# A change to a kernel

A Trainium2 kernel in raw Bass. Each change is traced through the code before it is run; then its result is given, and at the end why.

## The inputs

The reference program's inputs, by name, type and shape:

~~~text
L0_attn_x: float32 [8, 512, 128]
L0_attn_W_DKV: float32 [128, 32]
L0_attn_W_UK: float32 [32, 128]
L0_attn_W_UV: float32 [32, 128]
L0_attn_W_UQ: float32 [128, 128]
L0_attn_W_O: float32 [128, 128]
L0_ffn_w_gate: float32 [352, 128]
L0_ffn_w_up: float32 [352, 128]
L0_ffn_w_down: float32 [128, 352]
L1_attn_qkv_w: float32 [384, 128]
L1_attn_qkv_b: float32 [384]
L1_attn_out_w: float32 [128, 128]
L1_attn_out_b: float32 [128]
L1_attn_decay_alpha: float32 [16]
L1_ffn_Wg: float32 [128, 32]
L1_ffn_W1: float32 [32, 128, 128]
L1_ffn_b1: float32 [32, 128]
L1_ffn_W2: float32 [32, 128, 128]
L1_ffn_b2: float32 [32, 128]
~~~

## The kernel

This version passes the check below. Parts that the changes do not touch are left out, as marked.

~~~python
from contextlib import ExitStack
import numpy as np
import concourse.bass as bass
from concourse import mybir
F32 = mybir.dt.float32
BF16 = mybir.dt.bfloat16
I32 = mybir.dt.int32
ALU = mybir.AluOpType
ACT = mybir.ActivationFunctionType
AX = mybir.AxisListType.X
P = 128
D = 128
SEQS = 8
T = 512
NT = T // P
TILES = SEQS * NT
HEADS = 16
HD = D // HEADS
LATENT = 32
FF = 352
FFC = 3
BLK = 16
EXPERTS = 32
SLOT_TILES = 96
HALF = HEADS // 2
PAIRS = HALF // 2
GROUP = 4
STEP_GROUPS = 3
LAYER_HALVES = 2 * SEQS
HALVES = 2 * LAYER_HALVES
STEPS = HALVES + 2
SCATTER_STEPS = range(LAYER_HALVES + 4, LAYER_HALVES + 8)
EXPERT_STEPS = range(LAYER_HALVES + 8, LAYER_HALVES + 16)
assert SLOT_TILES == STEP_GROUPS * GROUP * len(EXPERT_STEPS)
ROW = D + 1
NO_TOKEN = 2 * TILES * P
EPS = 1e-5
SCALE = float(1.0 / np.sqrt(np.float32(HD)))
Q_PARTS = (0, 0, 0, 1, 1, 2)
K_PARTS = (0, 1, 2, 0, 1, 0)
PRODUCT_ROWS = len(Q_PARTS) * HD
BIAS_ROWS = 2 * 2 * 3
MAX_ROW = PRODUCT_ROWS + BIAS_ROWS
ROWS = MAX_ROW + 3
A_ROWS = MAX_ROW
HEAD_ROWS = 64
assert ROWS <= HEAD_ROWS
NEG = -1e30
ROUND = 1.5 * 2.0 ** 23
# ... lines 50 to 52 left out
        a = [(i, [2 * p, 2 * p + 1]) for p in range(PAIRS) for i in range(NT)]
        b = [(kt, [2 * p, 2 * p + 1]) for kt in range(NT) for p in range(PAIRS)]
    else:
        heads_at_once = {1: 8, 2: 4, 3: 2, 4: 2}
        for i in reversed(range(NT)):
            n = heads_at_once[i + 1]
            a += [(i, list(range(h, h + n))) for h in range(0, HALF, n)]
        for kt in range(NT):
            n = heads_at_once[NT - kt]
            b += [(kt, list(range(h, h + n))) for h in range(0, HALF, n)]
    return a, b
RS_STEPS = 12
PV_LAG = 2
RING = 6
BANK_PAIRS = 3
def value_groups(layer):
    units = score_units(layer)[1]
    groups, heads = [], 4
    for m, (kt, hs) in enumerate(units):
        if heads >= 4:
            groups.append([])
            heads = 0
        groups[-1].append(m)
        heads += len(hs)
    assert heads >= 4
    return groups
def projections(layer):
    return ["C", "Q", "K"] if layer == 0 else ["Q", "K"]
def layer_of(half):
    return half // LAYER_HALVES
def finished(k):
    return (k - 4) // 2 if k % 2 == 0 else 2 * SEQS - 1
def routing_steps():
    at = {k: [] for k in range(STEPS)}
    for b in range(SEQS):
        k = 2 * b + 4
        if k < LAYER_HALVES:
            at[k] += [(9, ("LS", b))]
            at[k + 1] += [(1, ("LT", b)), (1, ("RS", b)), (6, ("LN", b)), (7, ("XT", b)), (9, ("LG", b)), (10, ("R0", b))]
            at[k + 2] += [(2, ("R1", b)), (3, ("R2", b)), (4, ("R3", b)), (6, ("R4", b)), (8, ("R5", b)), (10, ("RN", b))]
            at[k + 3] += [(3, ("R6", b)), (4, ("R7", b))] if k + 3 < LAYER_HALVES else [(1, ("R6", b)), (2, ("R7", b))]
# ... lines 94 to 156 left out
    def __init__(self, per_step):
        self.c = [0]
        for n in per_step:
            self.c.append(self.c[-1] + n)
    def at(self, k):
        return self.c[k]
ROUTE = tuple("R%d" % j for j in range(8))
MISC = ("PJ", "PN", "V", "MT", "OT", "ONT", "WO", "EX", "EH", "EY", "XT", "LG", "RN", "TE", "CT", "CB")
class Net:
    def __init__(self, nc, ins, out):
        self.nc, self.ins, self.out = nc, ins, out
        self.ctx = ExitStack()
    def sb(self, name, shape, dt=F32, ctx=None):
        return (ctx or self.ctx).enter_context(self.nc.sbuf_tensor(name, shape, dt))
    def pb(self, name, shape, dt=F32, ctx=None):
        return (ctx or self.ctx).enter_context(self.nc.psum_tensor(name, shape, dt))
    def sem(self, name, ctx=None):
        return (ctx or self.ctx).enter_context(self.nc.semaphore(name))
    def dram(self, name, shape, dt=F32):
        return self.nc.dram_tensor(name, shape, dt, kind="Internal").ap()
# ... lines 177 to 193 left out
    n.mean = n.sb("mean", [P, TILES])
    n.rstd = n.sb("rstd", [P, TILES])
# ... lines 196 to 214 left out
    n.misc_ready = n.sem("misc_ready")
# ... lines 216 to 221 left out
def load_xnT(n, sp, b):
    src = n.xnT_dram if b < SEQS else n.xnT1_dram
    sp.dma_start(n.xnT[:, b % 2, :], src[b % SEQS:b % SEQS + 1].rearrange("o d t -> d (o t)")).then_inc(n.xnT_loaded[b % 2], 16)
def load_stack(n, sp, half):
    t = half % 2
    for s, dst in enumerate((n.Q, n.K)):
        src = n.scr[half // 2 % 2, s, HALF * t:HALF * (t + 1)].rearrange("(q two) r t -> two r q t", two=2)
        for b in range(2):
            sp.dma_start(dst[HEAD_ROWS * b:HEAD_ROWS * b + PRODUCT_ROWS, half % 4], src[b]).then_inc(n.stack_loaded[half % 4], 16)
def split_in_three(n, pool, f, parts3, base, done):
    pool.tensor_tensor(f, f, parts3[0], ALU.subtract).then_inc(n.split_step, 1)
    pool.wait_ge(n.split_step, base + 1)
    pool.tensor_tensor(parts3[1], f, n.zeros[0:f.shape[0], :], ALU.add).then_inc(n.split_step, 1)
    pool.wait_ge(n.split_step, base + 2)
    pool.tensor_tensor(parts3[2], f, parts3[1], ALU.subtract).then_inc(done, 1)
QUANT_STEPS = 7
UP = 2.0 ** 64
OVER_TWO = 0x20800000
HALVES_AT_TWO = 0x0B400000
HALVES_UP = 1.5 * 2.0 ** -42
def quant_scales(dve, v, am, sc, rs, least, sem, base):
    dve.tensor_reduce(am, v, AX, ALU.max, apply_absolute_value=True).then_inc(sem, 1)
    dve.wait_ge(sem, base + 1)
    dve.scalar_tensor_tensor(sc, am, float(np.float32(1.0 / 6.0)) * UP, least, ALU.mult, ALU.max).then_inc(sem, 1)
    dve.wait_ge(sem, base + 2)
    dve.reciprocal(rs, sc).then_inc(sem, 1)
def quant_grid(dve, v, rs, x, unit, sem, base):
    dve.wait_ge(sem, base + 3)
    dve.tensor_tensor(blocks(x), blocks(v), bc(rs, BLK), ALU.mult).then_inc(sem, 1)
    dve.wait_ge(sem, base + 4)
    dve.tensor_scalar(unit.bitcast(I32), x.bitcast(I32), OVER_TWO, HALVES_AT_TWO, ALU.bitwise_and, ALU.bitwise_or
                      ).then_inc(sem, 1)
    dve.wait_ge(sem, base + 5)
    dve.scalar_tensor_tensor(x, unit, HALVES_UP, x, ALU.max, ALU.add).then_inc(sem, 1)
    dve.wait_ge(sem, base + 6)
    dve.scalar_tensor_tensor(x, unit, HALVES_UP, x, ALU.max, ALU.subtract).then_inc(sem, 1)
def bc(ap, n):
    return ap.unsqueeze(2).broadcast_to([ap.shape[0], ap.shape[1], n])
def blocks(ap):
    return ap.rearrange("p (m k) -> p m k", k=BLK)
def run_ffn_steps(stages, between=None):
    for it in range(-2, SEQS + 1):
        for at, (off, f) in enumerate(stages):
            if between is not None:
                between(it, at)
            if 0 <= it + off < SEQS:
                f(it + off, (it + off) % 2)
def first_layer_ffn(n):
    nc, I = n.nc, n.ins
    HW = NT * FF
    A = HEADS // 2 + 1
    W = 2 * FFC * D + FF
    rem = FF - 2 * P
    x_v = I["L0_attn_x"].rearrange("b (i p) d -> p (b i) d", p=P)
    with ExitStack() as c:
# ... lines 277 to 305 left out
        S = {x: n.sem("ffn_" + x, c) for x in (
# ... lines 307 to 317 left out
        STATS = TILES + 8
        with nc.Block() as block:
            @block.sync
            def _(sp):
# ... lines 322 to 359 left out
                sp.wait_ge(al_stored, 16)
                sp.wait_ge(n.aw_loaded[0], weights)
                sp.wait_ge(tables_loaded, 16 * 6)
                sp.wait_ge(slots_zeroed, 16 * (SLOT_TILES // NT))
            @block.vector
            def _(dve):
                step = 0
                def then(ins):
                    nonlocal step
                    ins.then_inc(al_step, 1)
                    step += 1
                    dve.wait_ge(al_step, step)
# ... lines 372 to 384 left out
                def statistics():
# ... lines 386 to 390 left out
                    dve.wait_ge(bn_step, v)
                    dve.tensor_tensor(n.mean[:], st[:, :, 1], st[:, :, 4], ALU.add).then_inc(bn_step, 1)
                    dve.tensor_tensor(dm[:], st[:, :, 1], st[:, :, 4], ALU.subtract).then_inc(bn_step, 1)
                    dve.tensor_tensor(m2[:], st[:, :, 2], st[:, :, 5], ALU.add).then_inc(bn_step, 1)
                    dve.wait_ge(bn_step, v + 3)
                    dve.tensor_scalar(n.mean[:], n.mean[:], 0.5, None, ALU.mult).then_inc(bn_step, 1)
                    dve.tensor_tensor(dm[:], dm[:], dm[:], ALU.mult).then_inc(bn_step, 1)
                    dve.wait_ge(bn_step, v + 5)
# ... lines 399 to 401 left out
                    dve.wait_ge(sd_ready, 1)
                    dve.reciprocal(n.rstd[:], sd[:]).then_inc(bn_step, 1)
                def scales(w, b, p):
                    dve.wait_ge(*((S["normed"], 2 * b + 2) if w == "x" else (S["h_ready"], NT * b + NT)))
                    if b:
                        dve.wait_ge(S[w + "_q"], b)
                    quant_scales(dve, blocks(buf[w + "v"][:, p]), buf[w + "am"][:], buf[w + "sc"][:],
                                 buf[w + "rs"][:], least[:, 0:buf[w + "sc"].shape[1]], S[w + "_grid"], QUANT_STEPS * b)
                def grid(w, b, p):
                    quant_grid(dve, buf[w + "v"][:, p], buf[w + "rs"][:], buf[w + "n"][:], buf[w + "u"][:],
                               S[w + "_grid"], QUANT_STEPS * b)
                def sx(b, p):
                    if b != 1:
                        scales("x", b, p)
                        grid("x", b, p)
                def sh(b, p):
                    scales("h", b, p)
                    grid("h", b, p)
                def multiply(b, p, tiles):
                    for i in tiles:
                        dve.wait_ge(S["silu"], NT * b + i + 1)
                        dve.tensor_tensor(buf["hv"][:, p, i * FF:(i + 1) * FF], ps_u[:, i % 2, 0:FF],
                                          silu[:, i % 2, :], ALU.mult).then_inc(S["h_ready"], 1)
                def sm(b, p):
                    if b == 0:
                        scales("x", 1, 1)
                        grid("x", 1, 1)
                    multiply(b, p, (0, 1))
                def sm_rest(b, p):
                    multiply(b, p, (2, 3))
# ... lines 432 to 444 left out
                dve.wait_ge(w_gridded, QUANT_STEPS)
                dve.tensor_tensor(blocks(wt), blocks(wt), bc(w_sc, BLK), ALU.mult).then_inc(w_quantised, 1)
                statistics()
                run_ffn_steps([(0, sh), (1, sm), (2, sx), (1, sm_rest)])
# ... lines 449 to 451 left out
            def _(act):
                def a1_rest(b, p):
                    act.wait_ge(S["xn_turned"], b + 1)
                    if b >= 2:
                        act.wait_ge(stored[p], 16 * (b // 2))
                    act.activation(xnT[:, p, :], ps_n[:], ACT.Copy).then_inc(S["xn_kept"], 1)
                def a5(b, p):
                    act.wait_ge(S["xq_turned"], b + 1)
                    if b:
                        act.wait_ge(S["gate_up"], NT * b)
                    act.activation(xqT[:], ps_x[:], ACT.Copy).then_inc(S["xq_kept"], 1)
                    gates(b, (0, 1))
                def gates(b, tiles):
                    for i in tiles:
                        act.wait_ge(S["gate_up"], NT * b + i + 1)
                        if i >= 2 or b:
                            act.wait_ge(S["h_ready"], NT * b + i - 1)
                        act.activation(silu[:, i % 2, :], ps_g[:, i % 2, 0:FF], ACT.Silu).then_inc(S["silu"], 1)
                def a5_rest(b, p):
                    gates(b, (2, 3))
                def add(b, p):
                    act.wait_ge(S["down"], b + 1)
                    act.activation(n.x[:, b * NT:(b + 1) * NT, :], ps_d[:], ACT.Copy).then_inc(S["added"], 1)
                def a10(b, p):
                    for q in range(FFC):
                        act.wait_ge(S["hq_turned"], FFC * b + q + 1)
                        if b:
                            act.wait_ge(S["down"], b)
                        r = P if q < 2 else rem
                        act.activation(hqT[0:r, q, :], ps_h[0:r, :], ACT.Copy).then_inc(S["hq_kept"], 1)
                def project(it, at):
                    if it != SEQS - 2 or at not in (0, 2, 3):
                        return
                    which = (0, 2, 3).index(at)
                    act.wait_ge(n.misc_ready, which + 1)
                    if which == 0:
                        act.activation(n.ckv[:, 0, :], ps_n[0:LATENT, :], ACT.Copy).then_inc(n.misc_free, 1)
                        return
                    scale = SCALE if which == 1 else 1.0
                    act.activation(n.qkf[:, which - 1, :], ps_n[:], ACT.Copy, bias=0.0, scale=scale)
                    act.activation(n.parts[:, which - 1, 0, :], ps_n[:], ACT.Copy, bias=0.0, scale=scale).then_inc(n.misc_free, 1)
# ... lines 493 to 514 left out
            def _(pool):
                def nx(b, p):
                    if b == 0:
                        pool.wait_ge(bn_step, STATS)
                    if b >= 2:
                        pool.wait_ge(S["xn_turned"], b - 1)
                        pool.wait_ge(S["x_grid"], QUANT_STEPS * (b - 1))
                    tiles = slice(b * NT, (b + 1) * NT)
                    xv = buf["xv"][:, p, :].rearrange("p (i d) -> p i d", d=D)
                    pool.tensor_tensor(xv, n.x[:, tiles, :], bc(n.mean[:, tiles], D), ALU.subtract).then_inc(S["normed"], 1)
                    pool.wait_ge(S["normed"], 2 * b + 1)
                    pool.tensor_tensor(xv, xv, bc(n.rstd[:, tiles], D), ALU.mult).then_inc(S["normed"], 1)
                def scale(w, b, p, turned):
                    pool.wait_ge(S[w + "_grid"], QUANT_STEPS * (b + 1))
                    if b >= 2:
                        pool.wait_ge(S[w + "q_turned"], turned * (b - 1))
                    pool.tensor_tensor(blocks(buf[w + "t"][:, p]), blocks(buf[w + "n"][:]),
                                       bc(buf[w + "sc"][:], BLK), ALU.mult).then_inc(S[w + "_q"], 1)
                def scale_h(b, p):
                    scale("h", b, p, FFC)
                def scale_x(b, p):
                    scale("x", b, p, 1)
# ... lines 537 to 550 left out
                pool.wait_ge(al_row, 2)
                pool.tensor_tensor(pata[:], pata[:], qb[:, 0, :], ALU.subtract).then_inc(al_row, 1)
                pool.wait_ge(v_zeroed, 1)
                for r in range(4):
# ... lines 555 to 557 left out
                pool.wait_ge(al_row, 4)
                pool.tensor_tensor(qb[:, 2, :], pata[:], qb[:, 1, :], ALU.subtract).then_inc(al_row, 1)
                def split(it, at):
                    s = {(SEQS - 2, 2): 0, (SEQS - 1, 1): 1}.get((it, at))
                    if s is not None:
                        pool.wait_ge(memsets, 1)
                        pool.wait_ge(n.misc_free, s + 2)
                        split_in_three(n, pool, n.qkf[:, s, :], [n.parts[:, s, x, :] for x in range(3)], 2 * s, n.parts_ready)
# ... lines 566 to 569 left out
            def _(pe):
                def p1(b, p):
                    pe.wait_ge(S["normed"], 2 * b + 2)
                    if b:
                        pe.wait_ge(S["xn_kept"], b)
                    for i in range(NT):
                        m = pe.transpose(ps_n[:, i * P:(i + 1) * P], buf["xv"][:, p, i * D:(i + 1) * D], n.ident[:])
                    m.then_inc(S["xn_turned"], 1)
                def p5(b, p):
                    pe.wait_ge(S["x_q"], b + 1)
                    if b:
                        pe.wait_ge(S["xq_kept"], b)
                    for i in range(NT):
                        m = pe.transpose(ps_x[:, i * P:(i + 1) * P], buf["xt"][:, p, i * D:(i + 1) * D], n.ident[:])
                    m.then_inc(S["xq_turned"], 1)
                    pe.wait_ge(S["xq_kept"], b + 1)
                    if b == 0:
                        pe.wait_ge(w_kept, 4)
                    gate_up(b, (0, 1))
                def p5_rest(b, p):
                    gate_up(b, (2, 3))
                def gate_up(b, tiles):
                    for i in tiles:
                        if i >= 2 or b:
                            pe.wait_ge(S["h_ready"], NT * b + i - 1)
                        pe.matmul(ps_g[:, i % 2, 0:FF], xqT[:, i * P:(i + 1) * P], wguT[:, 0:FF], start=True, stop=True)
                        pe.matmul(ps_u[:, i % 2, 0:FF], xqT[:, i * P:(i + 1) * P], wguT[:, FF:2 * FF],
                                  start=True, stop=True).then_inc(S["gate_up"], 1)
# ... lines 598 to 646 left out
def allocate_attention_weights(n, c, layer):
    rows = {"q": P, "k": P, "v": P, "o": P, "bv": P, "dkv": P, "bq": P, "bqs": P, "bk": P}
    cols = {"dkv": LATENT, "bq": 1, "bqs": 1, "bk": 1}
    n.aw[layer] = {x: n.sb(f"aw{layer}_{x}", [m, cols.get(x, D)], ctx=c)
                   for x, m in rows.items() if (x in ("q", "k", "v", "o") or (x == "dkv") == (layer == 0))}
def load_attention_weights(n, sp, layer):
    I, a = n.ins, n.aw[layer]
# ... lines 654 to 670 left out
def attention(n):
    nc, I = n.nc, n.ins
    with ExitStack() as c:
        L = "a_"
        W = n.aw
        Q, K, V = n.Q, n.K, n.V
# ... lines 677 to 684 left out
        ON = n.sb(L + "ON", [P, NT, D], ctx=c)
        ONT = n.sb(L + "ONT", [P, T], ctx=c)
# ... lines 687 to 696 left out
        misc_ready, misc_free, parts_ready, parts_written = n.misc_ready, n.misc_free, n.parts_ready, n.parts_written
# ... lines 698 to 700 left out
        xn1 = n.sb("xn1", [P, NT, D], ctx=c)
        xnT1 = n.sb("xnT1", [P, T], ctx=c)
        stats = n.sb("ln_stats", [P, NT, 6], ctx=c)
        mean, dm, m2, rstd = (n.sb("ln_" + x, [P, NT], ctx=c) for x in ("mean", "dm", "m2", "rstd"))
        ln_step, xn_ready, xnT1_stored, eyes, bias_scaled, xn_copied, root_guessed, rooted = (
            n.sem(x, c) for x in ("ln_step", "xn_ready", "xnT1_stored", "alpha_eyes", "bias_scaled", "xn_copied",
                                  "root_guessed", "rooted"))
# ... lines 708 to 711 left out
        def counts(*kinds):
            return Counts([sum(x[0] in kinds for x in scripts[k]) for k in range(STEPS)])
# ... lines 714 to 721 left out
        def wait_for_banks(pe, what, u):
            r = place_of[what, u]
            if r >= BANK_PAIRS:
                earlier, v = in_order[r - BANK_PAIRS]
                pe.wait_ge(a_free if earlier == "A" else p_ready, v + 1)
            return r % BANK_PAIRS
        def ot_index(k, pos):
            return nOT.at(k) + sum(x[0] == "OT" for x in scripts[k][:pos])
        def misc_index(k, pos):
            return nM.at(k) + sum(x[0] in MISC for x in scripts[k][:pos])
        def find_misc(k, what):
            return misc_index(k, scripts[k].index(what))
        logits_taken = {arg: misc_index(k, pos) + 1 for k in range(STEPS)
                        for pos, (what, arg) in enumerate(scripts[k]) if what == "LG"}
        xn_turned = {arg: misc_index(k, pos) + 1 for k in range(STEPS)
                     for pos, (what, arg) in enumerate(scripts[k]) if what == "XT"}
        def loads(half):
            return half // 4 + 1
        def stacks(half):
            return 64 * loads(half) + (32 if layer_of(half) == 1 else 0)
# ... lines 742 to 752 left out
        E = EXPERTS
        logits, pr, eq = (n.sb("r_" + x, [P, NT, E], ctx=c) for x in ("logits", "pr", "eq"))
        count = n.sb("r_count", [P, NT, E], BF16, ctx=c)
        small = n.sb("r_small", [P, 9, NT], ctx=c)
        combine, before = (n.sb("r_" + x, [P, TILES, E], ctx=c) for x in ("combine", "before"))
        ys = [spare[:, 0, :], spare[:, 1, :], before[:, 0:NT * D // E, :].rearrange("p t e -> p (t e)")]
        sent_id = n.sb("r_sent_id", [P, 2, G3, GROUP], I32, ctx=c)
        slot_sum = n.sb("r_slot_sum", [P, 2, TILES], ctx=c)
        tail = TILES * ROW
        hot = [n.slots_flat[:, tail + j * TILES * E // 2:tail + (j + 1) * TILES * E // 2].bitcast(BF16)
               .rearrange("p (t e) -> p t e", e=E) for j in range(2)]
        work = n.slots_flat[:, tail + TILES * E:tail + 2 * TILES * E].rearrange("p (t e) -> p t e", e=E)
        run, nt, first = (n.sb("r_" + x, [P, E], ctx=c) for x in ("run", "nt", "first"))
        ends = [n.sb(f"r_ends{j}", [P, E], ctx=c) for j in range(2)]
        cmp = n.sb("r_cmp", [SLOT_TILES, E], ctx=c)
        te = n.sb("r_te", [SLOT_TILES, 1], ctx=c)
        ct = n.slots_flat[0:E + 1, tail:tail + T]
        chain, shifted, acted, gap_ready, count_ready, combined, slots_ready, te_ready = (
            n.sem("r_" + x, c) for x in ("chain", "shifted", "acted", "gap_ready", "count_ready", "combined",
                                         "slots_ready", "tile_experts_ready"))
        placed = n.sem("slots_filled", c)
        h_made, ones_row = (n.sem(x, c) for x in ("expert_h_made", "combine_ones"))
        xs_loaded = [n.sem(f"slots_loaded{e}", c) for e in range(G3)]
        w_loaded = [n.sem(f"expert_loaded{e}", c) for e in range(G3)]
        results_sent = [n.sem(f"results_sent{e}", c) for e in range(G3)]
        ids_set = n.sem("row_ids_set", c)
        results_loaded = [n.sem(f"results_loaded{q}", c) for q in range(4)]
        added = n.sem("choices_added", c)
        out_stored = n.sem("out_stored", c)
        out_v = n.out.rearrange("b (i p) d -> p (b i) d", p=P)
        def expert_round(k):
            return k - EXPERT_STEPS[0] + 1
        with nc.Block() as block:
            @block.sync
            def _(sp):
                def write_parts(k, p, s, rows):
                    sp.wait_ge(parts_ready, nQK.at(k) + (2 if k == 0 else 0) + s + 1)
                    for r in rows:
                        sp.dma_start(scr[p, s, :, r * HD:(r + 1) * HD, :], parts[:, s, (Q_PARTS, K_PARTS)[s][r], :]
                                     ).then_inc(parts_written, 16)
                def fetch_stack(k):
                    if k % 2 == 0:
                        write_parts(k, (k // 2 + 1) % 2, 1, range(len(K_PARTS) - 1, len(K_PARTS)))
                        sp.wait_ge(parts_written, 16 * 12 * ((nQK.at(k) + (2 if k == 0 else 0) + 2) // 2))
                    load_stack(n, sp, k + 2)
                def load_bias_rows(half):
                    t = half % 2
                    src = n.qrows[HALF * t:HALF * (t + 1)].rearrange("(q two) r t -> two r q t", two=2)
                    for b in range(2):
                        rows = HEAD_ROWS * b
                        sp.dma_start(Q[rows + PRODUCT_ROWS:rows + MAX_ROW, half % 4], src[b]).then_inc(stack_loaded[half % 4], 16)
                def load_weights(e, first_tile):
                    for t in range(GROUP):
                        x = sp.value_load(n.tile_expert[0:1, first_tile + t:first_tile + t + 1], min_val=0, max_val=EXPERTS - 1)
                        sp.dma_start(ew[:, e, t, :], I["expert_w"][bass.ds(x, 1)].rearrange("o d h -> d (o h)")
                                     ).then_inc(w_loaded[e], 16)
                def slot_rows(dram, group):
                    return dram.rearrange("(g t p) d -> g p t d", t=GROUP, p=P)[group]
                def load_results(b):
                    for j in range(2):
                        row = (j * TILES + b * NT) * P
                        sp.dma_start(got[:, b % 4, j], n.y_dram[row:row + T].rearrange("(i p) d -> p i d", p=P)
                                     ).then_inc(results_loaded[b % 4], 16)
                def store_x(b0, b1):
                    sp.dma_start(out_v[:, b0 * NT:b1 * NT, :], n.x[:, b0 * NT:b1 * NT, :]).then_inc(out_stored, 16)
# ... lines 818 to 880 left out
            def _(pe):
                def touched(above, hf):
                    if above:
                        return slice(HEAD_ROWS * hf, P)
                    return slice(0, HEAD_ROWS * (hf + 1))
                def masked(o, quarters, mask, above):
                    for b, hf in quarters:
                        rows = slice(HEAD_ROWS * b, HEAD_ROWS * (b + 1))
                        cols = touched(above, hf)
                        m = pe.matmul(o[b][HEAD_ROWS * hf:HEAD_ROWS * (hf + 1), cols], n.eye[rows], mask[rows, hf, cols],
                                      start=False, stop=True)
                    return m
                def biased(o, quarters, pair, sign, parts_):
                    for s in range(parts_):
                        for b, hf in quarters:
                            rows = slice(HEAD_ROWS * b, HEAD_ROWS * (b + 1))
                            cols = touched(sign == 0, hf)
                            m = pe.matmul(o[b][HEAD_ROWS * hf:HEAD_ROWS * (hf + 1), cols], n.alpha_eye[rows, pair, s],
                                          n.dist[rows, sign, hf, cols], start=False, stop=(s == parts_ - 1))
                    return m
                quarters = [(b, hf) for hf in range(2) for b in range(2)]
                def step(k):
                    t = k % 2
                    for pos, (what, arg) in enumerate(scripts[k]):
# ... lines 905 to 942 left out
                        elif what == "XT":
                            pe.wait_ge(xn_ready, arg + 1)
                            for i in range(NT):
                                m = pe.transpose(psM[:, i * P:(i + 1) * P], xn1[:, i, :], n.ident[:])
# ... lines 947 to 967 left out
                        elif what == "CT":
                            if arg == 0:
                                pe.wait_ge(combined, SEQS)
                            for i in range(NT):
                                m = pe.transpose(psM[0:E, i * P:(i + 1) * P], combine[:, arg * NT + i, :], n.ident[:])
# ... lines 973 to 1059 left out
                        elif what == "OT":
                            pe.wait_ge(o_copied, nO.at(k) + (1 if k == STEPS - 1 and arg == 1 else 0))
                            for i in range(NT):
                                m = pe.transpose(psM[:, i * P:(i + 1) * P], Ob[:, arg, i * P:(i + 1) * P], n.ident[:])
# ... lines 1064 to 1077 left out
            def _(act):
# ... lines 1079 to 1095 left out
                def step(k):
# ... lines 1097 to 1100 left out
                    for pos, (what, arg) in enumerate(scripts[k]):
# ... lines 1102 to 1108 left out
                        elif what == "B":
# ... lines 1110 to 1116 left out
                            act.activation(Pt[:, u % RING, :, 0:w], psS[:, place_of["B", u] % BANK_PAIRS, :, 0:w],
                                           ACT.Exp).then_inc(p_ready, 1)
                        elif what == "V" and k // 2 < SEQS:
                            act.wait_ge(misc_ready, misc_index(k, pos) + 1)
                            if k > 2:
# ... lines 1122 to 1131 left out
                            if arg:
                                act.wait_ge(xnT1_stored, 16 * arg)
                            act.activation(xnT1[:], psM[:], ACT.Copy).then_inc(misc_free, 1)
                        elif what == "R0":
                            act.wait_ge(shifted, arg + 1)
                            act.activation(pr[:], pr[:], ACT.Exp).then_inc(acted, 1)
                        elif what == "R5":
                            act.wait_ge(gap_ready, arg + 1)
                            act.activation(small[:, 6, :], small[:, 6, :], ACT.Exp).then_inc(acted, 1)
                        elif what == "CT":
                            if arg == 0:
                                act.wait_ge(slots_ready, 2)
                                act.activation(ct[E:E + 1].rearrange("p (i t) -> p i t", i=NT),
                                               n.ones_b[E:E + 1].unsqueeze(1).broadcast_to([1, NT, P]), ACT.Copy
                                               ).then_inc(ones_row, 1)
                            act.wait_ge(misc_ready, misc_index(k, pos) + 1)
                            act.activation(ct[0:E], psM[0:E, :], ACT.Copy).then_inc(misc_free, 1)
                        elif what == "EG":
                            act.wait_ge(misc_free, find_misc(k, ("EH", G3 - 1)) + 1)
                            act.activation(hT[:], hx[:], ACT.Gelu).then_inc(h_made, 1)
                        elif what == "EY":
                            act.wait_ge(misc_ready, misc_index(k, pos) + 1)
                            if expert_round(k) > 1:
                                act.wait_ge(results_sent[arg], 16 * GROUP * (expert_round(k) - 1))
                            act.activation(ys[arg], psM[:], ACT.Copy).then_inc(misc_free, 1)
# ... lines 1157 to 1162 left out
            def _(dve):
                chained = 0
                def then(ins):
                    nonlocal chained
                    ins.then_inc(chain, 1)
                    chained += 1
                    dve.wait_ge(chain, chained)
                def find_top(top):
                    then(dve.tensor_reduce(top, pr[:], AX, ALU.max))
                    then(dve.tensor_tensor(eq[:], pr[:], bc(top, E), ALU.is_equal))
                    then(dve.tensor_tensor(eq[:], eq[:], n.expert[:].unsqueeze(1).broadcast_to([P, NT, E]), ALU.mult))
                def mark_top(ix, hot_j):
                    then(dve.tensor_reduce(ix, eq[:], AX, ALU.min))
                    then(dve.tensor_tensor(hot_j, n.expert[:].unsqueeze(1).broadcast_to([P, NT, E]), bc(ix, E), ALU.is_equal))
                def route(b, stage):
                    tiles = slice(b * NT, (b + 1) * NT)
                    hot_b = [hot[j][:, tiles, :] for j in range(2)]
                    weight = [n.weights[:, j, tiles] for j in range(2)]
                    mx, sm, rs, top1, top2, id1, dif, id2, w_0 = (small[:, j, :] for j in range(9))
                    if stage == "R0":
                        dve.wait_ge(misc_free, logits_taken[b])
                        then(dve.tensor_reduce(mx, logits[:], AX, ALU.max))
                        dve.tensor_tensor(pr[:], logits[:], bc(mx, E), ALU.subtract).then_inc(shifted, 1)
                    elif stage == "R1":
                        dve.wait_ge(acted, 2 * b + 1)
                        then(dve.tensor_reduce(sm, pr[:], AX, ALU.add))
                        then(dve.reciprocal(rs, sm))
                        then(dve.tensor_tensor(pr[:], pr[:], bc(rs, E), ALU.mult))
                    elif stage == "R2":
                        find_top(top1)
                    elif stage == "R3":
                        mark_top(id1, hot_b[0])
                        then(dve.scalar_tensor_tensor(pr[:], hot_b[0], -4.0, pr[:], ALU.mult, ALU.add))
                    elif stage == "R4":
                        find_top(top2)
                    elif stage == "R5":
                        mark_top(id2, hot_b[1])
                        dve.tensor_tensor(count[:], hot_b[0], hot_b[1], ALU.add).then_inc(count_ready, 1)
                        dve.tensor_tensor(dif, top2, top1, ALU.subtract).then_inc(gap_ready, 1)
                    elif stage == "R6":
                        dve.wait_ge(acted, 2 * b + 2)
                        then(dve.tensor_scalar(w_0, dif, 1.0, None, ALU.add))
                        then(dve.reciprocal(weight[0], w_0))
                        then(dve.tensor_tensor(weight[1], dif, weight[0], ALU.mult))
                    elif stage == "R7":
                        then(dve.tensor_tensor(pr[:], hot_b[0], bc(weight[0], E), ALU.mult))
                        then(dve.tensor_tensor(eq[:], hot_b[1], bc(weight[1], E), ALU.mult))
                        dve.tensor_tensor(combine[:, tiles, :], eq[:], pr[:], ALU.add).then_inc(combined, 1)
                def place(stage):
                    if stage == 0:
                        then(dve.tensor_scalar(nt[:], run[:], 1.0 / P, (P - 1) / P - 0.498, ALU.mult, ALU.add))
                        then(dve.tensor_scalar(nt[:], nt[:], ROUND, None, ALU.add))
                        then(dve.tensor_scalar(nt[:], nt[:], -ROUND, None, ALU.add))
                        then(dve.tensor_copy(ends[0][:], nt[:]))
                        for at, d in enumerate((1, 2, 4, 8, 16)):
                            src, dst = ends[at % 2], ends[1 - at % 2]
                            dve.tensor_copy(dst[:, 0:d], src[:, 0:d])
                            then(dve.tensor_tensor(dst[:, d:], src[:, d:], src[:, :E - d], ALU.add))
                        then(dve.tensor_scalar(cmp[:], ends[1][0:SLOT_TILES, :], n.slot_tile[:], None, ALU.is_le))
                        then(dve.tensor_reduce(te[:], cmp[:], AX, ALU.add))
                        dve.tensor_scalar(te[:], te[:], float(E - 1), None, ALU.min).then_inc(te_ready, 1)
                        then(dve.tensor_tensor(first[:], ends[1][:], nt[:], ALU.subtract))
                        then(dve.tensor_scalar(first[:], first[:], float(P), None, ALU.mult))
                        then(dve.tensor_tensor(before[:], before[:], first[:].unsqueeze(1).broadcast_to([P, TILES, E]), ALU.add))
                    else:
                        j = stage - 1
                        then(dve.tensor_tensor(work[:], before[:], hot[j], ALU.mult))
                        then(dve.tensor_reduce(slot_sum[:, j, :], work[:], AX, ALU.add))
                        dve.tensor_copy(n.slots[:, j, :], slot_sum[:, j, :]).then_inc(slots_ready, 1)
                def add_choices(b):
                    dve.wait_ge(results_loaded[b % 4], 32 * (b // 4 + 1))
                    for j in range(2):
                        for i in range(NT):
                            t = b * NT + i
                            if j:
                                dve.wait_ge(added, 2 * NT * b + i + 1)
                            dve.scalar_tensor_tensor(n.x[:, t, :], got[:, b % 4, j, i, :], n.weights[:, j, t:t + 1],
                                                     n.x[:, t, :], ALU.mult, ALU.add).then_inc(added, 1)
                def split_max(f, base):
                    dve.tensor_copy(msplit[:, :, :, 0, :], f).then_inc(max_split, 1)
                    dve.wait_ge(max_split, base + 1)
                    dve.tensor_tensor(f, f, msplit[:, :, :, 0, :], ALU.subtract).then_inc(max_split, 1)
                    dve.wait_ge(max_split, base + 2)
                    dve.tensor_copy(msplit[:, :, :, 1, :], f).then_inc(max_split, 1)
                    dve.wait_ge(max_split, base + 3)
                    dve.tensor_tensor(msplit[:, :, :, 2, :], f, msplit[:, :, :, 1, :], ALU.subtract).then_inc(max_split, 1)
                def step(k):
                    for pos, (what, arg) in enumerate(scripts[k]):
# ... lines 1251 to 1263 left out
                                dve.wait_ge(misc_ready, find_misc(k - 1, ("MT", 0)) + 1)
                            split_max(maxes[:, (k - 1) % 2], 4 * nMT.at(k))
                        elif what == "LS":
                            b = arg
                            dve.wait_ge(misc_free, find_misc(k, ("WO", 0)) + 1)
                            for i in range(NT):
                                dve.bn_stats(stats[:, i, :], n.x[:, b * NT + i, :]).then_inc(ln_step, 1)
                        elif what == "LT":
                            b = arg
                            dve.wait_ge(ln_step, 9 * b + 4)
                            if b:
                                dve.wait_ge(rooted, RS_STEPS * b)
                            dve.tensor_tensor(mean[:], stats[:, :, 1], stats[:, :, 4], ALU.add).then_inc(ln_step, 1)
                            dve.tensor_tensor(dm[:], stats[:, :, 1], stats[:, :, 4], ALU.subtract).then_inc(ln_step, 1)
                            dve.tensor_tensor(m2[:], stats[:, :, 2], stats[:, :, 5], ALU.add).then_inc(ln_step, 1)
                            dve.wait_ge(ln_step, 9 * b + 7)
                            dve.tensor_scalar(mean[:], mean[:], 0.5, None, ALU.mult).then_inc(ln_step, 1)
                            dve.tensor_tensor(dm[:], dm[:], dm[:], ALU.mult).then_inc(ln_step, 1)
                            dve.wait_ge(ln_step, 9 * b + 9)
                            then(dve.scalar_tensor_tensor(m2[:], dm[:], float(P // 4), m2[:], ALU.mult, ALU.add))
                            then(dve.tensor_scalar(m2[:], m2[:], 1.0 / D, EPS, ALU.mult, ALU.add))
                            dve.tensor_scalar(rstd[:].bitcast(I32), m2[:].bitcast(I32), -0.5, float(0x5F3759DF), ALU.mult, ALU.add
                                              ).then_inc(root_guessed, 1)
                        elif what == "LN":
                            b = arg
                            dve.wait_ge(rooted, RS_STEPS * (b + 1))
                            if b:
                                dve.wait_ge(xn_copied, b)
                                dve.wait_ge(misc_ready, xn_turned[b - 1])
                            for i in range(NT):
                                m = dve.tensor_scalar(xn1[:, i, :], n.x[:, b * NT + i, :],
                                                      mean[:, i:i + 1], rstd[:, i:i + 1], ALU.subtract, ALU.mult)
                            m.then_inc(xn_ready, 1)
                        elif what == "LG":
                            dve.wait_ge(misc_ready, misc_index(k, pos) + 1)
                            dve.tensor_copy(logits[:], psM[:, 0:NT * E].rearrange("p (i e) -> p i e", e=E)).then_inc(misc_free, 1)
# ... lines 1300 to 1375 left out
            def _(pool):
                def scatter(index):
                    j, t = index // TILES, index % TILES
                    pool.indirect_dma_start(
                        out=n.xs_dram, out_offset=bass.IndirectOffsetOnAxis(ap=n.slots[:, j, t:t + 1], axis=0),
                        in_=n.slots_flat[:, t * ROW:(t + 1) * ROW], in_offset=None).then_inc(placed, 16)
                def set_ids(j):
                    pool.tensor_copy(ids, n.row_id[:, j, :]).then_inc(ids_set, 1)
                    pool.wait_ge(ids_set, j + 1)
                def send_result(k, e, i):
                    if i == 0:
                        pool.wait_ge(misc_free, find_misc(k, ("EY", e)) + 1)
                    pool.indirect_dma_start(
                        out=n.y_dram, out_offset=bass.IndirectOffsetOnAxis(ap=sent_id[:, k % 2, e, i:i + 1], axis=0),
                        in_=ys[e][:, i * D:(i + 1) * D], in_offset=None).then_inc(results_sent[e], 16)
                def inverse_root(b):
                    pool.wait_ge(root_guessed, b + 1)
                    done = RS_STEPS * b
                    for _ in range(3):
                        pool.tensor_tensor(dm[:], rstd[:], rstd[:], ALU.mult).then_inc(rooted, 1)
                        pool.wait_ge(rooted, done + 1)
                        pool.tensor_tensor(dm[:], dm[:], m2[:], ALU.mult).then_inc(rooted, 1)
                        pool.wait_ge(rooted, done + 2)
                        pool.tensor_scalar(dm[:], dm[:], -0.5, 1.5, ALU.mult, ALU.add).then_inc(rooted, 1)
                        pool.wait_ge(rooted, done + 3)
                        pool.tensor_tensor(rstd[:], rstd[:], dm[:], ALU.mult).then_inc(rooted, 1)
                        done += 4
                        pool.wait_ge(rooted, done)
                to_send = []
                def step(k):
                    splits = nQK.at(k) + (2 if k == 0 else 0)
                    for pos, (what, arg) in enumerate(scripts[k]):
                        if what == "PN" and arg != "C":
                            pool.wait_ge(misc_free, misc_index(k, pos) + 1)
                            s = "QK".index(arg)
                            split_in_three(n, pool, qkf[:, s, :], [parts[:, s, x, :] for x in range(3)], 2 * splits, parts_ready)
                            splits += 1
                        elif what == "RS":
                            inverse_root(arg)
                        elif what == "LN":
                            b = arg
                            pool.wait_ge(xn_ready, b + 1)
                            pool.tensor_tensor(xn_all[:, b * NT:(b + 1) * NT, 0:D], xn1[:],
                                               n.zeros[:].rearrange("p (i d) -> p i d", d=D), ALU.add).then_inc(xn_copied, 1)
                        elif what == "A" and k in SCATTER_STEPS:
                            index = len(units[1][0]) * (k - SCATTER_STEPS[0]) + arg
                            if index % TILES == 0:
                                pool.wait_ge(xn_copied, SEQS)
                                if index:
                                    pool.wait_ge(placed, 16 * TILES)
                                set_ids(index // TILES)
                                pool.wait_ge(slots_ready, index // TILES + 1)
                            pool.wait_ge(a_free, nA.at(k) + arg)
                            scatter(index)
                        elif what == "EY":
                            to_send.extend((k, arg, i) for i in range(GROUP))
                        elif to_send and what == "A":
                            pool.wait_ge(a_free, nA.at(k) + arg)
                            send_result(*to_send.pop(0))
                        elif to_send and what == "B" and k == HALVES:
                            pool.wait_ge(p_ready, nB.at(k) + arg)
                            send_result(*to_send.pop(0))
# ... lines 1438 to 1451 left out
        n.slots_flat = n.sb("slots_flat", [P, TILES * ROW + 2 * TILES * EXPERTS])
        n.alpha_eye = n.sb("alpha_eye", [P, HEADS // 2, 3, HEAD_ROWS], BF16)
        n.slots = n.sb("slots", [P, 2, TILES], I32)
        n.weights = n.sb("weights", [P, 2, TILES])
        n.tile_expert = n.sb("tile_expert", [1, SLOT_TILES], I32)
        attention(n)
INPUTS = ['L0_attn_x', 'L0_attn_W_DKV', 'L0_attn_W_UK', 'L0_attn_W_UV', 'L0_attn_W_UQ', 'L0_attn_W_O',
# ... lines 1459 to 1461 left out
def const_arrays():
# ... lines 1463 to 1475 left out
    def by_halves(m):
        m = m.astype(np.float32).reshape(2, HEAD_ROWS, P).transpose(1, 0, 2).reshape(HEAD_ROWS, 2 * P)
        return np.concatenate([m, m])
# ... lines 1479 to 1482 left out
    return {
        "c_ident": np.eye(P, dtype=np.float32),
        "c_eye": np.tile(np.eye(HEAD_ROWS, dtype=np.float32), (2, 1)),
# ... lines 1486 to 1491 left out
        "c_qpat": np.tile(pat.reshape(-1, T), (2, 1)),
# ... lines 1493 to 1497 left out
def kernel(**inputs):
# ... lines 1499 to 1503 left out
    a["alpha_rows"] = np.tile(np.repeat(a["L1_attn_decay_alpha"], 4), 2).reshape(P, 1)
# ... lines 1505 to 1510 left out
    ins = {k: nc.dram_tensor("in_" + k, v.shape, mybir.dt.from_np(v.dtype), kind="ExternalInput").ap()
           for k, v in a.items()}
    out = nc.dram_tensor("out", (SEQS, T, D), F32, kind="ExternalOutput").ap()
# ... lines 1514 to 1517 left out
~~~

## The check

Each version is built for the chip and then run in the instruction-level simulator with its race detector on. The run must end, and the outputs must be finite and agree with the reference within bounds. A version can fail by a data race, a semaphore race, a deadlock, NaN or inf, wrong values, a read of memory that it has not written, or a refusal by the build. The simulator fills memory that was never written with NaN and refuses most reads of bytes that still belong to an earlier tile.

## Change 1, to the kernel above

~~~diff
--- before.py
+++ after.py
@@ -62,6 +62,7 @@
             b += [(kt, list(range(h, h + n))) for h in range(0, HALF, n)]
     return a, b
 RS_STEPS = 12
+POOL_ROWS = 6
 PV_LAG = 2
 RING = 6
 BANK_PAIRS = 3
@@ -771,6 +772,8 @@
             n.sem("r_" + x, c) for x in ("chain", "shifted", "acted", "gap_ready", "count_ready", "combined",
                                          "slots_ready", "tile_experts_ready"))
         placed = n.sem("slots_filled", c)
+        centred, weighed, mixed = (n.sem(x, c) for x in ("xn_centred", "r_weighed", "r_mixed"))
+        mix = n.sb("r_mix", [P, 2, NT, EXPERTS], ctx=c)
         h_made, ones_row = (n.sem(x, c) for x in ("expert_h_made", "combine_ones"))
         xs_loaded = [n.sem(f"slots_loaded{e}", c) for e in range(G3)]
         w_loaded = [n.sem(f"expert_loaded{e}", c) for e in range(G3)]
@@ -1203,11 +1206,7 @@
                         dve.wait_ge(acted, 2 * b + 2)
                         then(dve.tensor_scalar(w_0, dif, 1.0, None, ALU.add))
                         then(dve.reciprocal(weight[0], w_0))
-                        then(dve.tensor_tensor(weight[1], dif, weight[0], ALU.mult))
-                    elif stage == "R7":
-                        then(dve.tensor_tensor(pr[:], hot_b[0], bc(weight[0], E), ALU.mult))
-                        then(dve.tensor_tensor(eq[:], hot_b[1], bc(weight[1], E), ALU.mult))
-                        dve.tensor_tensor(combine[:, tiles, :], eq[:], pr[:], ALU.add).then_inc(combined, 1)
+                        dve.tensor_tensor(weight[1], dif, weight[0], ALU.mult).then_inc(weighed, 1)
                 def place(stage):
                     if stage == 0:
                         then(dve.tensor_scalar(nt[:], run[:], 1.0 / P, (P - 1) / P - 0.498, ALU.mult, ALU.add))
@@ -1273,6 +1272,7 @@
                             dve.wait_ge(ln_step, 9 * b + 4)
                             if b:
                                 dve.wait_ge(rooted, RS_STEPS * b)
+                                dve.wait_ge(xn_ready, b)
                             dve.tensor_tensor(mean[:], stats[:, :, 1], stats[:, :, 4], ALU.add).then_inc(ln_step, 1)
                             dve.tensor_tensor(dm[:], stats[:, :, 1], stats[:, :, 4], ALU.subtract).then_inc(ln_step, 1)
                             dve.tensor_tensor(m2[:], stats[:, :, 2], stats[:, :, 5], ALU.add).then_inc(ln_step, 1)
@@ -1284,7 +1284,7 @@
                             then(dve.tensor_scalar(m2[:], m2[:], 1.0 / D, EPS, ALU.mult, ALU.add))
                             dve.tensor_scalar(rstd[:].bitcast(I32), m2[:].bitcast(I32), -0.5, float(0x5F3759DF), ALU.mult, ALU.add
                                               ).then_inc(root_guessed, 1)
-                        elif what == "LN":
+                        elif what == "LN" and arg >= POOL_ROWS:
                             b = arg
                             dve.wait_ge(rooted, RS_STEPS * (b + 1))
                             if b:
@@ -1388,6 +1388,16 @@
                     pool.indirect_dma_start(
                         out=n.y_dram, out_offset=bass.IndirectOffsetOnAxis(ap=sent_id[:, k % 2, e, i:i + 1], axis=0),
                         in_=ys[e][:, i * D:(i + 1) * D], in_offset=None).then_inc(results_sent[e], 16)
+                def combine_choices(b):
+                    tiles = slice(b * NT, (b + 1) * NT)
+                    pool.wait_ge(weighed, b + 1)
+                    if b:
+                        pool.wait_ge(combined, b)
+                    for j in range(2):
+                        pool.tensor_tensor(mix[:, j], hot[j][:, tiles, :], bc(n.weights[:, j, tiles], E), ALU.mult
+                                           ).then_inc(mixed, 1)
+                    pool.wait_ge(mixed, 2 * b + 2)
+                    pool.tensor_tensor(combine[:, tiles, :], mix[:, 0], mix[:, 1], ALU.add).then_inc(combined, 1)
                 def inverse_root(b):
                     pool.wait_ge(root_guessed, b + 1)
                     done = RS_STEPS * b
@@ -1414,9 +1424,18 @@
                             inverse_root(arg)
                         elif what == "LN":
                             b = arg
+                            if b < POOL_ROWS:
+                                if b:
+                                    pool.wait_ge(misc_ready, xn_turned[b - 1])
+                                pool.tensor_tensor(xn1[:], n.x[:, b * NT:(b + 1) * NT, :], bc(mean[:], D), ALU.subtract
+                                                   ).then_inc(centred, 1)
+                                pool.wait_ge(centred, b + 1)
+                                pool.tensor_tensor(xn1[:], xn1[:], bc(rstd[:], D), ALU.mult).then_inc(xn_ready, 1)
                             pool.wait_ge(xn_ready, b + 1)
                             pool.tensor_tensor(xn_all[:, b * NT:(b + 1) * NT, 0:D], xn1[:],
                                                n.zeros[:].rearrange("p (i d) -> p i d", d=D), ALU.add).then_inc(xn_copied, 1)
+                        elif what == "R7":
+                            combine_choices(arg)
                         elif what == "A" and k in SCATTER_STEPS:
                             index = len(units[1][0]) * (k - SCATTER_STEPS[0]) + arg
                             if index % TILES == 0:
~~~

### Trace

1. Hunks, in order.
- `POOL_ROWS = 6` is a new constant.
- New semaphores `centred`, `weighed`, `mixed`; new SBUF buffer `mix` `[P, 2, NT, EXPERTS]` fp32, 2·4·32·4 = 1024 bytes per partition.
- Stage R6: the product into `weight[1]` now increments `weighed` instead of going through `then`. Stage R7 leaves the Vector engine.
- LT gains `dve.wait_ge(xn_ready, b)`.
- Vector LN runs only for `arg >= POOL_ROWS`.
- `combine_choices` is new on Pool: reads `hot`, `n.weights`; writes `mix`, `combine`; increments `mixed`, `combined`.
- Pool LN for b < 6 writes `xn1` in two operations from `n.x`, `mean`, `rstd`; Pool answers "R7".

2. Space and legality. Growth is 1 KiB and the total cannot be formed from the printed lines. Three semaphores are added. `mix[:, j]` is [128, 4, 32], `hot[j][:, tiles, :]` is [128, 4, 32] bf16, and `bc(n.weights[:, j, tiles], E)` is [128, 4, 32]. In LN, `n.x[:, b*NT:(b+1)*NT, :]`, `bc(mean[:], D)` and `xn1` are all [128, 4, 128]. All are in SBUF; the Trainium skill's GPSIMD page bars Pool only from PSUM, and no new Pool operand is there.

3. Inputs of Pool's LN. For b = 0, Pool has passed RS(0), which waits `root_guessed >= 1`. The Vector engine issued that guess after `dve.wait_ge(ln_step, 9 * b + 9)`, so the halved `mean` is complete. `n.x` was read by `bn_stats` after the wait on `misc_free` for WO, so its write precedes too. `rstd` is Pool's own, closed by `pool.wait_ge(rooted, done)` at 12. For b = 5 the same waits stand at `root_guessed >= 6` and `rooted` 72. Every input is written and ordered.

4. Does overwriting `xn1` disturb a reader? Its readers are PE's XT(b-1) and Pool's copy into `xn_all`. The first closes with `pool.wait_ge(misc_ready, xn_turned[b - 1])`. The second is Pool's own, and the new code has no wait on `xn_copied`. Each core handles the same 16 partitions in both instructions and takes its share of N+1 only after its share of N, so no cross-core dependency arises. RS(b) also waits on later Pool increments in between. The in-place multiply waits `centred >= b + 1`, and the copy waits `xn_ready >= b + 1`.

5. `mean` and `rstd` reuse. LT(b) rewrites `mean`, now read by Pool's LN(b-1). For b = 1, `dve.wait_ge(xn_ready, 1)` is met by LN(0)'s multiply, which itself waited for the subtract; both reads are finished. For b = 6 it waits 6, Pool's last increment. For b = 7 it waits 7, the Vector engine's LN(6). The old code also needed LN(6) before LT(7), since one `mean` is shared, so this does not wait on a later instruction.

6. Is `xn_ready` a semaphore race, with two engines incrementing? Pool gives 1 to 6. The Vector engine's first increment, for b = 6, follows `dve.wait_ge(xn_copied, 6)`; Pool's sixth copy waited `xn_ready >= 6`. Thus increment 7 is after all six, and no wait can be met by a different order.

7. R6 to Pool. `weight[0]` goes through `then`, so it is complete before the product is issued. `weighed` at b + 1 therefore covers both weights, and `hot` through the earlier `then` in R3 and R5. Later batches use other tile ranges of `hot` and `n.weights`. The next writers of `small`'s `dif` and `w_0` are later on the same Vector queue, with chained waits between; ACT's Exp on `dif` waits `gap_ready` of the next batch. `add_choices` reads `weight[1]` after `results_loaded`, which lies behind Pool's sends, themselves behind `weighed`.

8. `mix` reuse. b = 0: two products bring `mixed` to 2; the add waits 2 and sets `combined` to 1. b = 1: `combined >= 1` precedes rewriting `mix`, then `mixed` 4. b = 7: `combined >= 7`, `mixed` 16, `combined` 8. PE's CT waits `combined, SEQS` = 8, the same count as before.

9. Could Pool block in a cycle? For b = 0 the script places R6 and R7 in step 7, at 3 and 4; LT(1) and RS(1) are at 1 and LN(1) at 6. Pool runs RS(1), R7(0), LN(1). The Vector engine runs LT(1), waiting LN(0) of step 5, then R6(0), waiting ACT's R5 of step 6. PE's XT(1) at 7 waits Pool's LN(1). Each wait points backward in the script. Batch 5 has R6 and R7 at 1 and 2 of step 17. The scripts of batches 6 and 7 are partly left out; R6 must still precede R7 there, as the old code required.

10. What did Vector-side R7 order silently? `pr` and `eq` are no longer shared with R7, so R0 of the next batch is free. `hot` is different: `ct = n.slots_flat[0:E + 1, tail:tail + T]` spans 512 words, exactly `hot[0]`. ACT writes row E of `ct` after only `act.wait_ge(slots_ready, 2)`. Formerly R7 sat before `place` on the same queue, so that wait covered its reads. Now Pool's read of `hot[0]` on partition 32 is not directly covered.

11. Is there an indirect order? Pool's PN splits after R7 increment `parts_ready`; SP waits on it in `write_parts`, loads the stack for half k + 2, and the attention work on that stack feeds ACT. A split in step 20 thus comes before ACT's work around step 22. The second scatter pass starts at index 32, which is step 22 at 16 units per step, so `slots_ready` 2 belongs before that. Where CT(0) lies is in the left-out script. If it is near step 22 or later, the layer-1 chain orders the write; earlier, a race is possible. The main body of `ct` waits PE's transpose and hence `combined` 8, which closes it.

12. `combine` is written by Pool and read by PE after `combined`; `n.x` is rewritten for layer 1 only after `xn1` has gone through XT, behind Pool's read.

13. Forecast: no certain fault appears. The riskiest access is Pool's read of `hot[0]` against ACT's `ones_row` write, which rests on the step of CT and on the `parts_ready` chain; the other new accesses close on `xn_ready`, `weighed` and `combined`. A pass is likelier, with a data race as the main alternative.

Verdict before the run: it passes the check (chance of passing: 73 in 100).

### Result

The version failed with a data race.

~~~text
RaceCondition: Single-core race (core 0)
WRITE(slots_flat) without proper synchronization with prior op READ(slots_flat) which is Pool instruction #265, but this WRITE is only synchronized with Pool instructions through #263.
Prior Instruction I-22826 :  PL TensorTensor wait:S[r_combined]>=7 out=[dt.float32@r_mix_set:[[256, 128], [1, 128]]] in=[dt.bfloat16@slots_flat_set+9152:[[12352, 128], [1, 128]], dt.float32@weights_set+28:[[64, 128], [1, 4], [0, 32]]] op=AluOpType.mult  update:S[r_mixed]++1
Current Instruction I-19363 : ACT Activation wait:S[r_slots_ready]>=2 out=[dt.float32@slots_flat_set+201760:[[6176, 1], [1, 512]]] in=[dt.bfloat16@ones_b_set+4096:[[128, 1], [0, 4], [1, 128]], 0, 1, 0] func=ActivationFunctionType.Copy  update:S[combine_ones]++1
Prior Instruction Traceback:
  File
~~~

## Trying a fix

Step 10 found this. Pool #265 is batch 7's first product, reading `hot[0]` at 9152; the ACT write at 201760 is partition 32 of `ct`. `slots_ready` 2 reaches Pool only through #263, so `combined` 8 must precede the write. The message is cut at the traceback.

~~~diff
--- before.py
+++ after.py
@@ -1145,4 +1145,5 @@
                             if arg == 0:
                                 act.wait_ge(slots_ready, 2)
+                                act.wait_ge(combined, SEQS)
                                 act.activation(ct[E:E + 1].rearrange("p (i t) -> p i t", i=NT),
                                                n.ones_b[E:E + 1].unsqueeze(1).broadcast_to([1, NT, P]), ACT.Copy
~~~

The eighth increment of `combined` belongs to the add that waited `mixed` 16, so both products of batch 7 have ended before ACT writes row 32. PE already waits for that count before the transpose which ACT needs next, so a deadlock is unlikely. No memory or increment is added. What remains is another reader or writer in left-out lines that the first race hid, most likely around the reused tail of `slots_flat`. Chance of passing: 88 in 100.

The patched version passed the check.

The pass confirms that ACT's wait on `combined` closes the reported race, with no deadlock; the patched version was not run on a chip. It cures the fault and keeps the whole change, giving up only an overlap of the ones-row write with Pool's last products and the add that follows them. "`slots_ready` 2 reaches Pool only through #263" over-reads the message: it bounds ACT's order behind Pool by that number and names no semaphore as its source.

## Why change 1 failed

A write over reused bytes must be ordered after every earlier read of them; when a reader is on another engine, the order needs a wait, direct or through a chain, for an increment raised after that read. The message decides the case, since the printed code does not show where `CT` sits.

Before the change, R7 read `hot` on the Vector queue, ahead of `place` and with `then` waits, so ACT's wait on `slots_ready` covered the read. The calls of `place` are in left-out lines, so its position after R7 is inferred. A chip is exposed too, since the Trainium skill's architecture page says engines meet only at semaphores; an early write would put ones into partition 32's selection. Whether timing ever produces that was not run.

The trace in hindsight. Step 10 found the exact pair: "Now Pool's read of `hot[0]` on partition 32 is not directly covered." Step 11 then looked for cover in "the layer-1 chain orders the write", a chain through `parts_ready`, the SP loads and the attention work. That hung on where batch 7's R7 and `CT` sit, which the printed lines do not show (step 11 says so of `CT`), and it never followed one increment from Pool's read to ACT's write. The failing run shows that no chain orders this read before ACT's write, and the patched version passes with one direct wait.

Its scatter argument also points the wrong way. Second-pass scatters wait for `slots_ready` 2, which shows when ACT's gate may open; it does not show that Pool's R7 is done. In the printed code, `place` waits for nothing that `combine_choices` increments, and the ones-row write stands before ACT's `misc_ready` wait, so PE's `pe.wait_ge(combined, SEQS)` protects `ct[0:E]` only. Step 13 named the access as the riskiest and still forecast a pass without a closing line.

To carry over. When a read moves to another engine, look for every later writer of those bytes under any aliased name, and check that its waits, direct or through a chain, cover the new engine's read. An order supposed to come through a long chain must be followed increment by increment.
